# Batched graph-neighbour max aggregation, expert-gated causal attention and gated feed-forward

A Trainium2 kernel in raw Bass, and a series of changes to it. Each change is traced through the code, then its result is given.

The kernel runs a software pipeline over B batches. In phase p it normalises and ranks batch p + 1, gathers and aggregates neighbours for batch p, runs attention for batch p - 1 and the feed-forward tail for batch p - LAG. SP moves rows between HBM and SBUF, Pool gathers neighbour rows from the DRAM buffer `table`, PE computes into eight PSUM banks, and ACT and DVE evacuate, normalise and reduce. Semaphores from `psem` count steps within a phase and are cleared by DVE at the barrier that joins PE, ACT, SP and DVE. Of those made with `sem` directly, `table_stored`, `out_stored` and `gather_in` count across all phases. During setup SP fills rows `ZROW` to `ZROW + 7` of `table` from zrow and slices 1 to B - 1 from x2, all counted on `s_zero`.

## The inputs

The reference program's inputs, by name, type and shape:

~~~text
x: float32 [8, 1024, 128]
adj: int32 [8, 1024, 1024]
L0_gnn_W: float32 [256, 128]
L0_gnn_b: float32 [128]
L0_ffn_hl_w: float32 [4, 32, 128]
L0_ffn_hl_b: float32 [4, 32]
L0_ffn_wq: float32 [4, 4, 32, 32]
L0_ffn_wk: float32 [4, 32, 32]
L0_ffn_wv: float32 [4, 32, 32]
L0_ffn_gate_w: float32 [4, 4, 128]
L0_ffn_gate_b: float32 [4, 4]
L0_ffn_ln_g: float32 [32]
L0_ffn_ln_b: float32 [32]
L0_ffn_fc1_w: float32 [32, 32]
L0_ffn_fc1_b: float32 [32]
L0_ffn_fc2_w: float32 [32, 32]
L0_ffn_fc2_b: float32 [32]
L0_ffn_fnorm_g: float32 [32]
L0_ffn_fnorm_b: float32 [32]
L0_ffn_fgate_w: float32 [4, 128]
~~~

## The kernel

This version passes the check below. Parts that the changes do not touch are left out, as marked.

~~~python
import concourse.bass as bass
from concourse import mybir
from contextlib import ExitStack
def build(nc, x, adj, gnn_w, gnn_b, hl_t, hl_brow, hl_bcol, wq_t, wk_t, wv_t, gate_t, gate_b,
          ln_g, ln_b, fc1_t, fc1_b, fc2_t, fc2_b, fn_g, fn_b, fgate_t, out):
    F32, F32R, BF16 = mybir.dt.float32, mybir.dt.float32r, mybir.dt.bfloat16
    U32, I32 = mybir.dt.uint32, mybir.dt.int32
    ALU = mybir.AluOpType
    ACT = mybir.ActivationFunctionType
    AX = mybir.AxisListType
    B, N, C = x.shape
    P = 128
    T = N // P
    NH, NE, D = 4, 4, 32
    TOP = 25
    ROUNDS = -(-(TOP + 1) // 8)
    ZROW = B * N
    NEG = -1.0e30
    HALF = N // 2
    SCALE = float(D) ** 0.5
    EPS1, EPS2 = 1e-5, 1e-8
    LAG = 4
    rows = lambda a: a.rearrange("b (t p) c -> b p t c", p=P)
    x_v, out_v = rows(x), rows(out)
    adj_v = adj.rearrange("b (t p) m -> b t p m", p=P)
    table = nc.dram_tensor("table", (B * N + 8, C), F32, kind="Internal").ap()
    table_v = rows(table[0:B * N, :].rearrange("(b n) c -> b n c", n=N))
    x2_d = rows(nc.dram_tensor("x2_rows", (B, N, C), F32, kind="Internal").ap())
    mix_d = rows(nc.dram_tensor("mixed_rows", (B, N, C), F32, kind="Internal").ap())
    ctx = ExitStack()
    with ctx:
        sb = lambda name, shape, dt=F32: ctx.enter_context(nc.sbuf_tensor(name, shape, dt))
        sem = lambda name: ctx.enter_context(nc.semaphore(name))
        ident = sb("ident", [P, P])
        identb = sb("identb", [P, P], BF16)
        mask_qk = sb("mask_qk", [P, P], BF16)
        mask_kq = sb("mask_kq", [P, P], BF16)
        ones_row = sb("ones_row", [1, P])
        ones_den = sb("ones_den", [P, D])
        head_avg = sb("head_avg", [P, P])
        prio = sb("prio", [P, N])
        zrow = sb("zrow", [8, C])
        eps = sb("eps", [P, 2])
        ready = sb("ready", [1, 1])
        w_gnn = sb("w_gnn", [P, 2, C])
        b_gnn = sb("b_gnn", [1, C])
        w_hl = sb("w_hl", [P, NH * D])
        w_hlrep = sb("w_hlrep", [P, NH, 4, D])
        b_hlrow = sb("b_hlrow", [1, NH * D])
        b_hlrep = sb("b_hlrep", [P, NH])
        NW = NH * NE + NH + NH
        w_hi = sb("w_hi", [P, NW, D], F32R)
        w_lo = sb("w_lo", [P, NW, D], F32R)
        w_q = sb("w_q", [P, NH * NE, 3, D], F32R)
        w_k = sb("w_k", [P, NH, 3, D], F32R)
        w_v = sb("w_v", [P, NH, D], F32R)
        w_gate = sb("w_gate", [P, NH, NE])
        b_gate = sb("b_gate", [P, NH, NE])
        w_fc1 = sb("w_fc1", [P, P])
        w_fc2 = sb("w_fc2", [P, P])
        w_fg = sb("w_fg", [P, NH])
        cols = {k: sb(k + "_col", [P, 1]) for k in ("ln_g", "ln_b", "fc1_b", "fc2_b", "fn_g", "fn_b")}
        xa = sb("xa", [P, T, C])
        stats = sb("stats", [P, T, 6])
        mv = sb("mv", [P, T, 2])
        rstd = sb("rstd", [P, T])
        xn = sb("xn", [P, T, C])
        adj_t = [sb(f"adj_t{i}", [P, N], I32) for i in range(2)]
        score = sb("score", [P, N])
        prio_i = score[:, :].bitcast(I32)
        top = sb("top", [P, T, 8 * ROUNDS])
        index = sb("index", [P, T, 8 * ROUNDS], U32)
        floor = sb("floor", [P, T])
        fetched = [sb(f"fetched{i}", [P, TOP, C]) for i in range(2)]
        w_in = fetched[0][:, :, :].rearrange("p r c -> p (r c)")[:, 0:NW * D]\
            .rearrange("p (w d) -> p w d", d=D)
        agg = sb("agg", [P, T, C])
        xr = sb("xr", [P, T, C])
        xnr = sb("xnr", [P, T, C])
        agg_t = sb("agg_t", [P, N])
        xn_t = sb("xn_t", [P, N])
        x2 = sb("x2", [P, T, C])
        stats2 = sb("stats2", [P, T, 6])
        mv2 = sb("mv2", [P, T, 2])
        rstd2 = sb("rstd2", [P, T])
        xn2 = sb("xn2", [P, T, C])
        xn2_t = sb("xn2_t", [P, N])
        resid = sb("resid", [P, T, NH * D])
        sx_rep = [sb(f"sx_rep{i}", [P, N]) for i in range(2)]
        sx_st = sb("sx_st", [P, N], F32R)
        q_st = [sb(f"q_st{i}", [P, NE, N], F32R) for i in range(2)]
        k_st = [sb(f"k_st{i}", [P, N], F32R) for i in range(2)]
        v_sb = [sb(f"v_sb{i}", [P, T, D]) for i in range(2)]
        mx = sb("mx", [P, NE, T])
        mxb = sb("mxb", [P, NE, T // 2])
        mrow = sb("mrow", [NE * T, P], F32R)
        NP = 8
        probs_all = sb("probs", [P, NP * 512])
        probs = [probs_all[:, 512 * i:512 * (i + 1)] for i in range(NP)]
        o_t = sb("o_t", [P, N])
        lg = sb("lg", [P, T, NE])
        lg_s = sb("lg_s", [P, T, NE])
        lg_e = sb("lg_e", [P, T, NE])
        gs = sb("gs", [P, T, NE])
        g8 = sb("g8", [P, 3, T])
        wmix = sb("wmix", [P, N])
        mixed = sb("mixed", [P, T, NH, D])
        tm = sb("tm", [P, T, C])
        tx = sb("tx", [P, T, C])
        ty_t, tyc, tsq, trs = (probs_all[:, N * i:N * (i + 1)] for i in range(4))
        ty = xn2[:, :, :].rearrange("p t c -> p (t c)")
        tfx, tr, tz, tfo = o_t[:, :], agg_t[:, :], wmix[:, :], xn_t[:, :]
        tl = sb("tl", [P, 4, T, NH])
        t8 = sb("t8", [P, 3, T])
        tout = tm
        bank = [ctx.enter_context(nc.psum_tensor(f"bank{i}", [P, 512], F32)) for i in range(8)]
        G, MX, ST, PVO, PVD = bank[0:2], bank[2:4], bank[4:6], bank[6], bank[7]
        s_wload = sem("s_wload")
        s_wload2 = sem("s_wload2")
        s_const = sem("s_const")
        s_masks = sem("s_masks")
        s_wready = sem("s_wready")
        s_zero = sem("s_zero")
        x_in = sem("x_in")
        adj_in = [sem(f"adj_in{i}") for i in range(2)]
        table_stored = sem("table_stored")
        index_ready = sem("index_ready")
        tile_begun = sem("tile_begun")
        gather_in = [sem(f"gather_in{i}") for i in range(2)]
        fetched_read = sem("fetched_read")
        rows_in = sem("rows_in")
        x2_stored, mix_stored = sem("x2_stored"), sem("mix_stored")
        tail_in = sem("tail_in")
        out_stored = sem("out_stored")
        mrow_in = sem("mrow_in")
        go_pe, go_act, go_sp = sem("go_pe"), sem("go_act"), sem("go_sp")
        in_phase = []
        def psem(name):
            in_phase.append(sem(name))
            return in_phase[-1]
        pre_step = psem("pre_step")
        pre_act = psem("pre_act")
        rank_step = psem("rank_step")
        neigh_dve = psem("neigh_dve")
        post_pe, post_act, post_dve = psem("post_pe"), psem("post_act"), psem("post_dve")
        resid_pe, resid_dve = psem("resid_pe"), psem("resid_dve")
        job_pe = psem("job_pe")
        proj_act, proj_dve = psem("proj_act"), psem("proj_dve")
        mx_pe, mx_dve = psem("mx_pe"), psem("mx_dve")
        comb_dve = psem("comb_dve")
        mrow_act = psem("mrow_act")
        st_pe, exp_act, pv_pe = psem("st_pe"), psem("exp_act"), psem("pv_pe")
        norm_dve = psem("norm_dve")
        gate_dve, gate_act = psem("gate_dve"), psem("gate_act")
        tail_pe, tail_act, tail_dve = psem("tail_pe"), psem("tail_act"), psem("tail_dve")
        end_pe, end_act, end_sp = psem("end_pe"), psem("end_act"), psem("end_sp")
        BARRIER = [(end_pe, go_pe), (end_act, go_act), (end_sp, go_sp)]
        RANK = 2 * ROUNDS + 2
        INDEXED, FLOORED = RANK - 2, RANK - 1
        rank_at = lambda i, step: i * (RANK - 1) + min(step, RANK - 2)
        NORMED = 4
        POST_PE = ["agg0", "agg1", "xn0", "xn1", "h0", "h1", "xt0", "xt1"]
        POST_ACT = ["agg0", "agg1", "xn0", "xn1", "std", "xt0", "xt1"]
        POST_DVE = ["x20", "x21", "stat", "aggr", "rstd", "xn2"]
        at = lambda names, k: names.index(k) + 1
        NORM = 3
        PROJ = ["sx0", "sx1", "k0", "k1", "v"] + [f"q{e}{h}" for e in range(NE) for h in range(2)]
        GATE = ["lg", "row0", "row1"]
        JOBS = [(0, k) for k in PROJ] + [(0, "m")]
        for n in range(NH):
            if n + 1 < NH:
                JOBS += [(n + 1, k) for k in PROJ] + [(n + 1, "m")]
            JOBS += [(n, k) for k in GATE]
        assert len(JOBS) % 2 == 0
        P_ACT = ["sxr0", "sx0", "sxr1", "sx1", "k0", "k1", "v"] + PROJ[5:]
        P_DVE = ["sx0", "sx1", "k0", "k1"] + PROJ[5:]
        GATE_STEPS = ["lg", "max", "sub", "sum", "rec", "gs", "w0", "mix0", "w1", "mix1"]
        job_at = lambda n, k: JOBS.index((n, k)) + 1
        job_bank = lambda n, k: G[JOBS.index((n, k)) % 2]
        pact_at = lambda n, k: n * len(P_ACT) + P_ACT.index(k) + 1
        pdve_at = lambda n, k: n * len(P_DVE) + P_DVE.index(k) + 1
        gate_at = lambda n, k: n * len(GATE_STEPS) + GATE_STEPS.index(k) + 1
        def job_freed(n, k):
            if k in ("sx0", "sx1", "v"):
                return proj_act, pact_at(n, k)
            if k == "m":
                return mrow_act, n + 1
            if k in GATE:
                return gate_dve, gate_at(n, {"lg": "lg", "row0": "w0", "row1": "w1"}[k])
            return proj_dve, pdve_at(n, k)
        MAXT = [(i, kb, min(512, P * (i + 1) - 512 * kb)) for i in range(T) for kb in range(1 + i // 4)]
        STG = [(h, j, P * max(0, j - 4 * h)) for h in range(2) for j in range(4 * (h + 1))]
        NG, NT = len(STG), NE * len(STG)
        assert NT == NE * len(MAXT)
        LASTG = [max(g for g in range(NG) if STG[g][0] == h) for h in range(2)]
        T_PE = [k + h for k in ("t", "m1", "v1", "h1", "h2", "m2", "v2", "lg", "rw") for h in "01"]
        T_ACT = [k + h for k in ("t", "sq", "s1", "fx", "r1", "r2", "sz", "s2", "fo", "ex") for h in "01"]
        T_DVE = [k + h for k in ("y", "yc", "rs", "yn", "h1", "h2", "z", "zc", "rz", "zn",
                                 "lm", "ls", "su", "re", "gs", "om", "out") for h in "01"]
        def phases(e, stages, mine):
            def phase(p, kind=None):
                stages(p, kind)
                if mine is BARRIER:
                    e.drain()
                    for end, _ in BARRIER:
                        e.wait_ge(end, 1)
                    e.sem_clear(range(in_phase[0].num, in_phase[-1].num + 1))
                    for _, go in BARRIER:
                        e.drain().then_inc(go, 1)
                elif mine is not None:
                    end, go = mine
                    e.drain().then_inc(end, 1)
                    e.wait_ge(go, 1)
                    e.sem_clear(go)
            phase(-1)
            phase(0)
            phase(1)
            with e.Fori(2, LAG) as p:
                phase(p, kind=2)
            with e.Fori(LAG, B - 1) as p:
                phase(p, kind=LAG)
            phase(B - 1)
            phase(B)
            with e.Fori(B + 1, B + LAG) as p:
                phase(p, kind=B + 1)
        block = ctx.enter_context(nc.Block())
        def wait(e, s, value):
            if not isinstance(value, int) or value > 0:
                e.wait_ge(s, value)
        @block.sync
        def _(sp):
            sp.dma_start(w_gnn[:, :, :], gnn_w.rearrange("(a p) o -> p a o", p=P)).then_inc(s_wload, 16)
            sp.dma_start(w_hl[:, :], hl_t).then_inc(s_wload, 16)
            for r in range(4):
                q = slice(D * r, D * r + D)
                sp.dma_start(w_in[q, 0:16, :], wq_t).then_inc(s_wload, 16)
                sp.dma_start(w_in[q, 16:20, :], wk_t).then_inc(s_wload, 16)
                sp.dma_start(w_in[q, 20:24, :], wv_t).then_inc(s_wload, 16)
            sp.wait_ge(s_const, 1)
            sp.dma_start(table[ZROW:ZROW + 8, :], zrow[:, :]).then_inc(s_zero, 16)
            for b in range(1, B):
                sp.dma_start(table_v[b], x2[:, :, :]).then_inc(s_zero, 16)
            for r in range(4):
                q = slice(D * r, D * r + D)
                sp.dma_start(w_fc1[q, q], fc1_t).then_inc(s_wload, 16)
                sp.dma_start(w_fc2[q, q], fc2_t).then_inc(s_wload, 16)
            def load_adj(b, i):
                if i >= 2:
                    sp.wait_ge(rank_step, rank_at(i - 2, 1))
                sp.dma_start(adj_t[i % 2][:, :], adj_v[b, i]).then_inc(adj_in[i % 2], 16)
            def phase(p, kind=None):
                k = p if kind is None else kind
                pre, post, att, tail = k < B - 1, 0 <= k < B, 1 <= k <= B, k >= LAG
                if pre:
                    sp.dma_start(xa[:, :, :], x_v[p + 1]).then_inc(x_in, 16)
                    for i in range(2):
                        load_adj(p + 1, i)
                if post:
                    sp.dma_start(xr[:, :, :], x_v[p]).then_inc(rows_in, 16)
                    wait(sp, table_stored, 16 * (p + 1))
                    sp.dma_start(xnr[:, :, :], table_v[p]).then_inc(rows_in, 16)
                if tail:
                    b = p - LAG
                    if not pre:
                        wait(sp, out_stored, 16 * b)
                    wait(sp, mix_stored, 16 * (b + 1))
                    wait(sp, x2_stored, 16 * (b + 1))
                    sp.dma_start(tm[:, :, :], mix_d[b]).then_inc(tail_in, 16)
                    sp.dma_start(tx[:, :, :], x2_d[b]).then_inc(tail_in, 16)
                if tail:
                    wait(sp, tail_dve, at(T_DVE, "out1"))
                    sp.dma_start(out_v[b], tout[:, :, :]).then_inc(out_stored, 16)
                    if pre:
                        wait(sp, out_stored, 16 * (b + 1))
                if pre:
                    if k == 0:
                        sp.wait_ge(s_zero, 16 * B)
                    wait(sp, pre_step, NORMED)
                    sp.dma_start(table_v[p + 1], xn[:, :, :]).then_inc(table_stored, 16)
                for n in range(NH + 1):
                    if pre and n < 3:
                        for i in (2 * n + 2, 2 * n + 3):
                            load_adj(p + 1, i)
                    if n < NH and att:
                        wait(sp, mrow_act, n + 1)
                        sp.dma_start(q_st[n % 2][96:97, :, :].bitcast(F32)
                                     .rearrange("a e (t c) -> a (e t) c", c=P),
                                     mrow[:, :].bitcast(F32)).then_inc(mrow_in, 16)
                if att:
                    wait(sp, gate_dve, gate_at(NH - 1, "mix1"))
                    sp.dma_start(mix_d[p - 1], mixed[:, :, :, :].rearrange("p t n d -> p t (n d)"))\
                      .then_inc(mix_stored, 16)
                if post:
                    wait(sp, post_dve, at(POST_DVE, "x21"))
                    sp.dma_start(x2_d[p], x2[:, :, :]).then_inc(x2_stored, 16)
            phases(sp, phase, BARRIER[2])
            sp.wait_ge(out_stored, 16 * B)
        @block.gpsimd
        def _(pool):
            pool.memset(zrow[:, :], 0.0)
            pool.memset(x2[:, :, :], 0.0)
            pool.memset(w_fc1[:, :], 0.0)
            pool.memset(w_fc2[:, :], 0.0).then_inc(s_const, 1)
            pool.memset(ident[:, :], 0.0)
            pool.memset(identb[:, :], 0.0)
            pool.memset(mask_qk[:, :], 0.0)
            pool.memset(mask_kq[:, :], 0.0)
            pool.memset(ones_row[:, :], 1.0)
            pool.memset(eps[:, 0:1], EPS1)
            pool.memset(eps[:, 1:2], EPS2)
            pool.memset(ones_den[:, :], 1.0)
            pool.memset(head_avg[:, :], 0.0).then_inc(s_const, 1)
            pool.wait_ge(s_const, 2)
            for m in (ident, identb):
                pool.affine_select(out=m[:, :], in_=m[:, :], compare_op=ALU.not_equal, fill=1.0,
                                   base=0, pattern=[[-1, P]], channel_multiplier=1).then_inc(s_masks, 1)
            pool.affine_select(out=mask_qk[:, :], in_=mask_qk[:, :], compare_op=ALU.is_ge, fill=NEG,
                               base=0, pattern=[[-1, P]], channel_multiplier=1).then_inc(s_masks, 1)
            pool.affine_select(out=mask_kq[:, :], in_=mask_kq[:, :], compare_op=ALU.is_ge, fill=NEG,
                               base=0, pattern=[[1, P]], channel_multiplier=-1).then_inc(s_masks, 1)
            pool.wait_ge(s_masks, 4)
            for r in range(4):
                q = slice(D * r, D * r + D)
                pool.memset(head_avg[q, q], 1.0 / D).then_inc(s_masks, 1)
            pool.wait_ge(s_masks, 8)
            pool.iota(prio_i, pattern=[[-1, N]], base=ZROW, channel_multiplier=0)\
                .then_inc(s_const, 1)
            pool.wait_ge(s_zero, 16 * B)
            def phase(p, kind=None):
                k = p if kind is None else kind
                if not 0 <= k < B:
                    return
                pool.wait_ge(table_stored, 16 * (p + 1))
                for i in range(T):
                    pool.wait_ge(index_ready, p * T + i + 1)
                    if i >= 2 or k > 0:
                        pool.wait_ge(fetched_read, p * T + i - 1)
                    wait(pool, tile_begun, p * T + i)
                    pool.tensor_tensor(ready[:, :], zrow[0:1, 0:1], zrow[0:1, 0:1], ALU.add)\
                        .then_inc(tile_begun, 1)
                    for r in range(TOP):
                        pool.indirect_dma_start(
                            fetched[i % 2][:, r, :], None, table[:, :],
                            bass.IndirectOffsetOnAxis(ap=index[:, i, r:r + 1], axis=0))\
                            .then_inc(gather_in[i % 2], 16)
            phases(pool, phase, None)
        @block.scalar
        def _(act):
            act.dma_start(b_gnn[:, :], gnn_b).then_inc(s_wload2, 16)
            act.dma_start(b_hlrow[:, :], hl_brow).then_inc(s_wload2, 16)
            act.dma_start(w_gate[:, :, :], gate_t).then_inc(s_wload2, 16)
            act.dma_start(w_fg[:, :], fgate_t).then_inc(s_wload2, 16)
            act.dma_start(b_gate[:, :, :], gate_b.partition_broadcast(P)).then_inc(s_wload2, 16)
            for r in range(4):
                q = slice(D * r, D * r + D)
                act.dma_start(b_hlrep[q, :], hl_bcol).then_inc(s_wload2, 16)
                for name, src in (("ln_g", ln_g), ("ln_b", ln_b), ("fc1_b", fc1_b),
                                  ("fc2_b", fc2_b), ("fn_g", fn_g), ("fn_b", fn_b)):
                    act.dma_start(cols[name][q, :], src).then_inc(s_wload2, 16)
            act.wait_ge(s_wload2, 16 * (5 + 4 * 7))
            act.wait_ge(s_const, 3)
            def evac_post(b):
                for name, dst in (("agg", agg_t), ("xn", xn_t)):
                    for h in "01":
                        act.wait_ge(post_pe, at(POST_PE, name + h))
                        act.activation(dst[:, int(h) * HALF:(int(h) + 1) * HALF], G[int(h)][:, :],
                                       ACT.Copy).then_inc(post_act, 1)
                act.wait_ge(post_dve, at(POST_DVE, "aggr"))
                act.activation(rstd2[:, :], mv2[:, :, 1], ACT.Sqrt, bias=eps[:, 0:1]).then_inc(post_act, 1)
                for h in range(2):
                    act.wait_ge(post_pe, at(POST_PE, f"xt{h}"))
                    act.activation(xn2_t[:, h * HALF:(h + 1) * HALF], G[h][:, :], ACT.Copy)\
                       .then_inc(post_act, 1)
            def project(b, n):
                for h in range(2):
                    c = slice(h * HALF, (h + 1) * HALF)
                    act.wait_ge(job_pe, job_at(n, f"sx{h}"))
                    for dst in (sx_rep[n % 2], sx_st):
                        act.activation(dst[:, c], job_bank(n, f"sx{h}")[:, :], ACT.Identity,
                                       bias=b_hlrep[:, n:n + 1]).then_inc(proj_act, 1)
                for h in range(2):
                    c = slice(h * HALF, (h + 1) * HALF)
                    act.wait_ge(job_pe, job_at(n, f"k{h}"))
                    act.activation(k_st[n % 2][0:96, c], job_bank(n, f"k{h}")[0:96, :], ACT.Copy)\
                       .then_inc(proj_act, 1)
                act.wait_ge(job_pe, job_at(n, "v"))
                act.activation(v_sb[n % 2][:, :, :], job_bank(n, "v")[:, 0:T * D]
                               .rearrange("p (t d) -> p t d", d=D), ACT.Copy).then_inc(proj_act, 1)
                for e in range(NE):
                    for h in range(2):
                        c = slice(h * HALF, (h + 1) * HALF)
                        act.wait_ge(job_pe, job_at(n, f"q{e}{h}"))
                        act.activation(q_st[n % 2][0:96, e, c], job_bank(n, f"q{e}{h}")[0:96, :],
                                       ACT.Copy).then_inc(proj_act, 1)
            def max_rows(b, n, k):
                act.wait_ge(job_pe, job_at(n, "m"))
                if not (k == 1 and n == 0):
                    act.wait_ge(mrow_in, 16 * (b * NH + n))
                act.activation(mrow[:, :], job_bank(n, "m")[0:NE * T, 0:P], ACT.Copy, scale=-1.0)\
                   .then_inc(mrow_act, 1)
            def exps(b, n, k):
                for t in range(NT):
                    g, e = divmod(t, NE)
                    w = 512 - STG[g][2]
                    act.wait_ge(st_pe, n * NT + t + 1)
                    if e == 0 and n * NG + g >= 2:
                        act.wait_ge(pv_pe, n * NG + g - 1)
                    act.activation(probs[t % NP][:, 0:w], ST[t % 2][:, 0:w], ACT.Exp, scale=SCALE)\
                       .then_inc(exp_act, 1)
            def tail(b):
                h2 = lambda h: slice(int(h) * HALF, (int(h) + 1) * HALF)
                def step(name, dst, src, func, src_sem, value, **kw):
                    act.wait_ge(src_sem, value)
                    act.activation(dst, src, func, **kw).then_inc(tail_act, 1)
                for h in "01":
                    step("t", ty_t[:, h2(h)], G[int(h)][:, :], ACT.Copy, tail_pe, at(T_PE, "t" + h))
                for h in "01":
# ... lines 418 to 442 left out
            def phase(p, kind=None):
                k = p if kind is None else kind
                if k >= LAG:
                    tail(p - LAG)
                if k < B - 1:
                    act.wait_ge(pre_step, 2)
                    act.activation(rstd[:, :], mv[:, :, 1], ACT.Sqrt, bias=eps[:, 0:1])\
                       .then_inc(pre_act, 1)
                if 1 <= k <= B:
                    b = p - 1
                    project(b, 0)
                    max_rows(b, 0, k)
                    for n in range(NH):
                        if n + 1 < NH:
                            project(b, n + 1)
                        exps(b, n, k)
                        if n + 1 < NH:
                            max_rows(b, n + 1, k)
                        act.wait_ge(gate_dve, gate_at(n, "sub"))
                        act.activation(lg_e[:, :, :], lg_s[:, :, :], ACT.Exp).then_inc(gate_act, 1)
                if 0 <= k < B:
                    evac_post(p)
            phases(act, phase, BARRIER[1])
        @block.tensor
        def _(pe):
# ... lines 468 to 472 left out
            def job(b, n, k, first):
                j = JOBS.index((n, k))
                if j >= 2:
                    pe.wait_ge(*job_freed(*JOBS[j - 2]))
                return job_bank(n, k)
# ... lines 478 to 498 left out
            def max_tile(b, n, t, k):
# ... lines 500 to 508 left out
                last = mm(ps[:, 0:w], q_st[n % 2][0:96, e, i * P:(i + 1) * P],
                          k_st[n % 2][0:96, 512 * kb:512 * kb + w], start=True, stop=not diag)
                if diag:
                    last = mm(ps[:, w - P:w], identb[:, :], mask_qk[:, :], start=False, stop=True)
                last.then_inc(mx_pe, 1)
            def score_tile(b, n, t, k):
# ... lines 515 to 524 left out
                last = mm(ps[:, 0:w], k_st[n % 2][0:97, j * P:(j + 1) * P],
                          q_st[n % 2][0:97, e, h * HALF + off:(h + 1) * HALF], start=True, stop=not diag)
                if diag:
                    last = mm(ps[:, 0:P], identb[:, :], mask_kq[:, :], start=False, stop=True)
# ... lines 529 to 543 left out
            def max_rows(b, n, first):
                pe.wait_ge(comb_dve, n + 1)
                ps = job(b, n, "m", first)
                pe.transpose(ps[0:NE * T, 0:P], mx[:, :, :].rearrange("p e t -> p (e t)"), ident[:, :])\
                  .then_inc(job_pe, 1)
# ... lines 549 to 647 left out
            def phase(p, kind=None):
                k = p if kind is None else kind
                if k >= LAG:
                    tail(p - LAG, k)
                if 1 <= k <= B:
                    attention(p - 1, k)
                if 0 <= k < B:
                    post(p, k, k < LAG)
            phases(pe, phase, BARRIER[0])
        @block.vector
        def _(dve):
# ... lines 659 to 678 left out
            def normalise(src, st, m, rs, dst, s, base, std_act, std_value):
# ... lines 680 to 692 left out
                last.then_inc(s, 1)
            def pre(b, k):
                dve.wait_ge(x_in, 16 * (b + 1))
                if k >= 0:
                    dve.wait_ge(table_stored, 16 * b)
                normalise(xa, stats, mv, rstd, xn, pre_step, 0, pre_act, 1)
                if k >= 0:
                    dve.tensor_scalar(prio[:, :], prio[:, :], float(-N), None, ALU.add)\
                       .then_inc(pre_step, 1)
            def rank(b, i, step):
                if step == 0:
                    dve.wait_ge(adj_in[i % 2], (b * (T // 2) + i // 2 + 1) * 16)
                    if i > 0:
                        dve.wait_ge(rank_step, rank_at(i, 0))
                    elif not (isinstance(b, int) and b == 0):
                        dve.wait_ge(pre_step, NORMED + 1)
                    dve.scalar_tensor_tensor(score[:, :], adj_t[i % 2][:, :], 0.0, prio[:, :],
# ... lines 710 to 714 left out
                if step == INDEXED:
                    dve.tensor_scalar(index[:, i, :], top[:, i, :], -1.0, float(ZROW),
                                      ALU.mult, ALU.add).then_inc(index_ready, 1)
                elif step == FLOORED:
                    dve.tensor_scalar(floor[:, i:i + 1], top[:, i, TOP:TOP + 1], 0.0, NEG,
# ... lines 720 to 724 left out
            def neighbours(b, i, step):
                if step == 0:
                    dve.wait_ge(gather_in[i % 2], (b * (T // 2) + i // 2 + 1) * 16 * TOP)
                    dve.tensor_reduce(agg[:, i, :], fetched[i % 2][:, :, :].rearrange("p r c -> p c r"),
                                      AX.X, ALU.max).then_inc(fetched_read, 1)
                else:
                    dve.wait_ge(fetched_read, b * T + i + 1)
                    dve.tensor_scalar(agg[:, i, :], agg[:, i, :], floor[:, i:i + 1], None, ALU.max)\
                       .then_inc(neigh_dve, 1)
            STEPS = 2 + RANK
            def gnn_step(p, k, s):
                i, r = divmod(s, STEPS)
                if r < 2:
                    if 0 <= k < B:
                        neighbours(p, i, r)
                elif k < B - 1:
                    rank(p + 1, i, r - 2)
            def post(b, k, resids):
                for h in range(2):
# ... lines 744 to 748 left out
                    ts = slice(4 * h, 4 * h + 4)
                    dve.scalar_tensor_tensor(x2[:, ts, :], G[h][:, :].rearrange("p (t c) -> p t c", c=C),
                                             0.0, xr[:, ts, :], ALU.max, ALU.add).then_inc(post_dve, 1)
                dve.wait_ge(post_dve, at(POST_DVE, "x21"))
                normalise(x2, stats2, mv2, rstd2, xn2, post_dve, at(POST_DVE, "x21"),
                          post_act, at(POST_ACT, "std"))
                if resids:
# ... lines 756 to 783 left out
            def max_tile(b, n, t):
                e, m = divmod(t, len(MAXT))
                i, kb, w = MAXT[m]
                dve.wait_ge(mx_pe, n * NT + t + 1)
                dst = mx[:, e, i:i + 1] if kb == 0 else mxb[:, e, i - 4:i - 3]
                dve.tensor_reduce(dst, MX[t % 2][:, 0:w], AX.X, ALU.max).then_inc(mx_dve, 1)
            def combine(b, n):
                dve.wait_ge(mx_dve, (n + 1) * NT)
                dve.tensor_tensor(mx[:, :, 4:8], mx[:, :, 4:8], mxb[:, :, :], ALU.max)\
                   .then_inc(comb_dve, 1)
            def norm(b, n, h):
                c = slice(h * HALF, (h + 1) * HALF)
                dve.wait_ge(pv_pe, n * NG + LASTG[h] + 1)
                dve.reciprocal(o_t[:, c], PVD[:, :]).then_inc(norm_dve, 1)
                dve.wait_ge(norm_dve, NORM * (n * 2 + h) + 1)
                dve.scalar_tensor_tensor(o_t[:, c], sx_rep[n % 2][:, c], 0.0, o_t[:, c],
                                         ALU.not_equal, ALU.mult).then_inc(norm_dve, 1)
                dve.wait_ge(norm_dve, NORM * (n * 2 + h) + 2)
                dve.tensor_tensor(o_t[:, c], o_t[:, c], PVO[:, :], ALU.mult).then_inc(norm_dve, 1)
            def over(small, like):
                return small.unsqueeze(len(small.shape)).broadcast_to(like)
            def softmax4(src, work, part, exped, dst, s, a_sem, a_value, at_step, keys):
                t = src.shape[1]
                dve.tensor_reduce(part[0], src, AX.X, ALU.max).then_inc(s, 1)
                dve.wait_ge(s, at_step(keys[0]))
                dve.tensor_tensor(work, src, over(part[0], [P, t, 4]), ALU.subtract).then_inc(s, 1)
                dve.wait_ge(a_sem, a_value)
                dve.tensor_reduce(part[1], exped, AX.X, ALU.add).then_inc(s, 1)
                dve.wait_ge(s, at_step(keys[2]))
                dve.reciprocal(part[2], part[1]).then_inc(s, 1)
                dve.wait_ge(s, at_step(keys[3]))
                dve.tensor_tensor(dst, exped, over(part[2], [P, t, 4]), ALU.mult).then_inc(s, 1)
                dve.wait_ge(s, at_step(keys[4]))
            def gate(b, n, k):
                step = lambda key: gate_at(n, key)
                dve.wait_ge(job_pe, job_at(n, "lg"))
                dve.tensor_tensor(lg[:, :, :], job_bank(n, "lg")[:, 0:T * NE]
                                  .rearrange("p (t e) -> p t e", e=NE),
                                  b_gate[:, n:n + 1, :].broadcast_to([P, T, NE]), ALU.add)\
                   .then_inc(gate_dve, 1)
                dve.wait_ge(gate_dve, step("lg"))
# ... lines 825 to 829 left out
                for h in range(2):
# ... lines 831 to 838 left out
                    dve.tensor_reduce(mixed[:, ts, n, :], wmix[:, c]
                                      .rearrange("p (t e d) -> p t d e", e=NE, d=D),
                                      AX.X, ALU.add).then_inc(gate_dve, 1)
            def attention(p, k):
                b = p - 1
# ... lines 844 to 867 left out
            def tail(b, k):
                c2 = lambda h: slice(int(h) * HALF, (int(h) + 1) * HALF)
                def did(i):
                    i.then_inc(tail_dve, 1)
                def mine(key):
                    dve.wait_ge(tail_dve, at(T_DVE, key))
                dve.wait_ge(tail_in, 32 * (b + 1))
                r3 = lambda t_, h: t_[:, c2(h)].rearrange("p (t c) -> p t c", c=C)
                for h in "01":
                    ts = slice(4 * int(h), 4 * int(h) + 4)
                    did(dve.tensor_tensor(r3(ty, h), tm[:, ts, :], resid[:, ts, :], ALU.add))
                def layernorm(src, pkey, skey, z):
                    for h in "01":
                        dve.wait_ge(tail_pe, at(T_PE, pkey + h))
                        if z:
                            mine("z" + h)
                        did(dve.tensor_tensor(tyc[:, c2(h)], src[:, c2(h)], G[int(h)][:, :], ALU.subtract))
                    for h in "01":
                        dve.wait_ge(tail_act, at(T_ACT, skey + h))
                        did(dve.reciprocal(trs[:, c2(h)], trs[:, c2(h)]))
                    for h in "01":
                        mine(("rz" if z else "rs") + h)
                        did(dve.tensor_tensor(ty[:, c2(h)], tyc[:, c2(h)], trs[:, c2(h)], ALU.mult))
# ... lines 891 to 899 left out
                for h in "01":
                    mine("h2" + h)
                    did(dve.tensor_tensor(tz[:, c2(h)], tz[:, c2(h)], tfx[:, c2(h)], ALU.add))
                layernorm(tz, "m2", "s2", True)
                psl = lambda h: G[h][:, 0:16].rearrange("p (t n) -> p t n", n=NH)
# ... lines 905 to 912 left out
                for h in range(2):
                    dve.wait_ge(tail_act, at(T_ACT, f"ex{h}"))
                    did(dve.tensor_reduce(t8[:, 1, hs[h]], tl[:, 1, hs[h], :], AX.X, ALU.add))
                for h in range(2):
                    mine(f"su{h}")
# ... lines 918 to 929 left out
                for h in range(2):
                    mine(f"om{h}")
                    did(dve.tensor_tensor(tout[:, hs[h], :], r3(ty, h), tx[:, hs[h], :], ALU.add))
            def phase(p, kind=None):
                k = p if kind is None else kind
                if k >= LAG:
                    tail(p - LAG, k)
                if k < B - 1:
                    pre(p + 1, k)
                if 1 <= k <= B:
                    attention(p, k)
                else:
                    for s in range(STEPS * T):
                        gnn_step(p, k, s)
                if 0 <= k < B:
                    post(p, k, k < LAG)
            phases(dve, phase, BARRIER)
def kernel(x, adj, L0_gnn_W, L0_gnn_b, L0_ffn_hl_w, L0_ffn_hl_b, L0_ffn_wq, L0_ffn_wk, L0_ffn_wv,
# ... lines 948 to 971 left out
    args = [nc.dram_tensor(f"in_{k}", v.shape, mybir.dt.from_np(v.dtype), kind="ExternalInput").ap()
            for k, v in ins.items()]
    out = nc.dram_tensor("out", ins["x"].shape, mybir.dt.float32, kind="ExternalOutput").ap()
# ... lines 975 to 978 left out
~~~

## The check

Each version is built for the chip and then run in the instruction-level simulator with its race detector on. The run must end, and the outputs must be finite and agree with the reference within bounds. A version can fail by a data race (a PSUM bank conflict among them), a semaphore race, a deadlock, NaN or inf, wrong values, a read of memory that it has not written, or a refusal by the build. The simulator fills memory that was never written with NaN and refuses most reads of bytes that still belong to an earlier tile.

## Change 1, to the kernel above

~~~diff
--- before.py
+++ after.py
@@ -261,8 +261,7 @@
                     sp.dma_start(xnr[:, :, :], table_v[p]).then_inc(rows_in, 16)
                 if tail:
                     b = p - LAG
-                    if not pre:
-                        wait(sp, out_stored, 16 * b)
+                    wait(sp, out_stored, 16 * b)
                     wait(sp, mix_stored, 16 * (b + 1))
                     wait(sp, x2_stored, 16 * (b + 1))
                     sp.dma_start(tm[:, :, :], mix_d[b]).then_inc(tail_in, 16)
@@ -270,8 +269,6 @@
                 if tail:
                     wait(sp, tail_dve, at(T_DVE, "out1"))
                     sp.dma_start(out_v[b], tout[:, :, :]).then_inc(out_stored, 16)
-                    if pre:
-                        wait(sp, out_stored, 16 * (b + 1))
                 if pre:
                     if k == 0:
                         sp.wait_ge(s_zero, 16 * B)
~~~

The change makes the out_stored wait before the tm load unconditional and removes the wait that followed the output store in phases with pre. Two things are to be checked: whether each store from tout has finished before the next load overwrites tm, and whether the value 16 * b can be met in every pass of the loops, the first included.

tout is tm, so `sp.dma_start(out_v[b], tout[:, :, :]).then_inc(out_stored, 16)` reads the bytes that the next phase's load from `mix_d[b]` overwrites. Each phase with `k >= LAG` issues one store, for b = p - LAG running from 0 to B - 1. Ahead of the load for b exactly b stores have been issued, worth 16 * b, and the wait asks for all of that. A further store cannot add to the count, since it stands lower in the same phase. The store for b - 1 has thus landed before tm is loaded again. DVE's next writes into tout follow `dve.wait_ge(tail_in, 32 * (b + 1))`, which needs that load.

In the first pass p is LAG and b is 0, so the value 0 already holds. `out_stored` comes from `sem`, outside `in_phase`, and the `sem_clear` between phases leaves its total standing. A store that has been issued completes without anything behind the wait, so no pass can block. `sp.wait_ge(out_stored, 16 * B)` covers the last store.

Verdict: it passes the check.

Result: the version passed the check.

## Change 2, to the kernel above

~~~diff
--- before.py
+++ after.py
@@ -270,11 +270,7 @@
                 if tail:
                     wait(sp, tail_dve, at(T_DVE, "out1"))
                     sp.dma_start(out_v[b], tout[:, :, :]).then_inc(out_stored, 16)
-                    if pre:
-                        wait(sp, out_stored, 16 * (b + 1))
                 if pre:
-                    if k == 0:
-                        sp.wait_ge(s_zero, 16 * B)
                     wait(sp, pre_step, NORMED)
                     sp.dma_start(table_v[p + 1], xn[:, :, :]).then_inc(table_stored, 16)
                 for n in range(NH + 1):
~~~

The change removes two SP waits: the one on out_stored after the output store in phases with pre, and the one on s_zero in phase 0. Two things are to be checked: whether each store from tout finishes before the next load into tm, and whether the setup write of table_v[1] lands before xn is stored there.

In phases LAG to B - 2 the output store is followed on SP's queue by `sp.dma_start(table_v[p + 1], xn[:, :, :])`. The next phase has `post`, where `wait(sp, table_stored, 16 * (p + 1))` stands ahead of the tm load and counts that table store. The Trainium skill, "DMA: Bandwidth & Descriptors", says that an engine's semaphore increment lands only after every earlier write from that engine. xn has 128 partitions, so all 16 engines take part, and the full count shows that the output store has landed. From phase B - 1 on `not pre` holds, and `wait(sp, out_stored, 16 * b)` asks for every store issued so far.

The setup write of `table_v[1]` is issued before phase -1, and phase -1 then stores xn into `table_v[0]` on the same queue. In phase 0 SP waits for `table_stored` at 16 before the xnr load, and only further down stores xn into `table_v[1]`. That 16 comes from all 16 engines, each behind its setup writes. The placeholder rows have landed before xn replaces them.

Verdict: it passes the check.

Result: the version passed the check.

## Change 3, to the kernel above

~~~diff
--- before.py
+++ after.py
@@ -325,7 +325,7 @@
             pool.wait_ge(s_masks, 8)
             pool.iota(prio_i, pattern=[[-1, N]], base=ZROW, channel_multiplier=0)\
                 .then_inc(s_const, 1)
-            pool.wait_ge(s_zero, 16 * B)
+            pool.wait_ge(s_zero, 16)
             def phase(p, kind=None):
                 k = p if kind is None else kind
                 if not 0 <= k < B:
~~~

The change lowers the value of s_zero that Pool waits for before its phases from 16 * B to 16. Two things are to be checked: whether s_zero at 16 shows that the zrow transfer into table has landed before a gather reads it, and whether the setup reads of x2 end before post writes x2.

SP issues the zrow transfer and then B - 1 transfers of x2, each with `.then_inc(s_zero, 16)` and no wait between them, so they share one count that climbs to 16 * B. zrow has 8 partitions, so its transfer uses 8 engines. The Trainium skill, "DMA: Bandwidth & Descriptors", says that the sequencer adds the unused engines' 8 at once and each used engine adds 1 as its data lands. The other 8 engines can finish their share of the first x2 transfer: 8 + 8 = 16 with no row of zrow landed. Different transfers can meet the value 16, which makes Pool's wait a semaphore race.

For x2 the value shows nothing either. At 16 copies of x2 can still be running, whereas 16 * B leaves none.

On a chip the gathers also stand behind `pool.wait_ge(table_stored, 16 * (p + 1))`, counted by a later SP store on all 16 engines whose increments follow the setup writes. `post` comes behind those gathers through `gather_in`. Only the checker's rule is broken.

Verdict: it fails with a semaphore race.

Result: the version failed with a semaphore race.

~~~text
SemaphoreRace: Pool (I-477) waits for semaphore $105 s_zero >= 16, which can be met by SP (I-67) (incremented it to 16) and also by SP (I-74) (incremented it to 128): on hardware the wait may pass after either.
~~~
